# First full version of a hand-synchronised LayerNorm, causal-attention and gated-FFN kernel, with split float32r operands and a software-pipelined four-unit loop

A Trainium2 kernel in raw Bass, reviewed for correctness before it was run.

## The reference

~~~python
import numpy as np
import jax
import jax.numpy as jnp
def _softmax(x, axis=-1):
    return jax.nn.softmax(x, axis=axis)
def _gelu(x):
    return jax.nn.gelu(x, approximate=True)
def _silu(x):
    return jax.nn.silu(x)
def _sigmoid(x):
    return jax.nn.sigmoid(x)
def _layernorm(x, axis=-1, eps=1e-05):
    m = jnp.mean(x, axis=axis, keepdims=True)
    v = jnp.var(x, axis=axis, keepdims=True)
    return (x - m) / jnp.sqrt(v + eps)
def _scatter_add(tgt, idx, src, axis=0):
    return tgt.at[idx].add(src)
def _segment_sum(src, seg, n):
    return jax.ops.segment_sum(src, seg, n)
kernel_name = 'mk_recurrent_d1_jaxref_r8_dbb3de'
def setup_inputs(seed: int=0):
    np.random.seed(seed)
    _w = jnp.asarray
    def _L0_attn_setup():
        import jax, jax.numpy as jnp
        import numpy as np
        D_MODEL, NUM_HEADS, D_HEAD, SEQ, BATCH = (128, 16, 64, 512, 1)
        key = jax.random.key(seed)
        ks = jax.random.split(key, 5)
        scale = 1.0 / np.sqrt(D_MODEL)
        x = jax.random.normal(ks[0], (BATCH, SEQ, D_MODEL), dtype=jnp.float32)
        W_K = jax.random.normal(ks[1], (NUM_HEADS, D_HEAD, D_MODEL), dtype=jnp.float32) * scale
        W_Q = jax.random.normal(ks[2], (NUM_HEADS, D_HEAD, D_MODEL), dtype=jnp.float32) * scale
        W_V = jax.random.normal(ks[3], (NUM_HEADS, D_HEAD, D_MODEL), dtype=jnp.float32) * scale
        W_O = jax.random.normal(ks[4], (D_MODEL, NUM_HEADS * D_HEAD), dtype=jnp.float32) * scale
        return {'x': x, 'W_K': W_K, 'W_Q': W_Q, 'W_V': W_V, 'W_O': W_O}
    _L0_attn_in = _L0_attn_setup()
    def _L0_ffn_setup():
        import jax, jax.numpy as jnp
        import numpy as np
        HIDDEN = 128
        INTER = 512
        key = jax.random.key(seed)
        k1, k2, k3, k4, k5 = jax.random.split(key, 5)
        hidden_states = jax.random.normal(k1, (4, 256, HIDDEN), dtype=jnp.float32)
        W1 = jax.random.normal(k2, (HIDDEN, INTER), dtype=jnp.float32) * (1.0 / np.sqrt(HIDDEN))
        b1 = jax.random.normal(k3, (INTER,), dtype=jnp.float32) * 0.02
        W2 = jax.random.normal(k4, (INTER, HIDDEN), dtype=jnp.float32) * (1.0 / np.sqrt(INTER))
        b2 = jax.random.normal(k5, (HIDDEN,), dtype=jnp.float32) * 0.02
        return {'hidden_states': hidden_states, 'W1': W1, 'b1': b1, 'W2': W2, 'b2': b2}
    _L0_ffn_in = _L0_ffn_setup()
    _d = {'L0_attn_x': _L0_attn_in['x'], 'L0_attn_W_K': _L0_attn_in['W_K'], 'L0_attn_W_Q': _L0_attn_in['W_Q'], 'L0_attn_W_V': _L0_attn_in['W_V'], 'L0_attn_W_O': _L0_attn_in['W_O'], 'L0_ffn_W1': _L0_ffn_in['W1'], 'L0_ffn_b1': _L0_ffn_in['b1'], 'L0_ffn_W2': _L0_ffn_in['W2'], 'L0_ffn_b2': _L0_ffn_in['b2']}
    _x0 = _d['L0_attn_x']
    _d['L0_attn_x'] = jax.random.normal(jax.random.fold_in(jax.random.key(seed), 1), (4, 1024, 128), dtype=_x0.dtype)
    del _x0
    return _d
def reference(L0_attn_x, L0_attn_W_K, L0_attn_W_Q, L0_attn_W_V, L0_attn_W_O, L0_ffn_W1, L0_ffn_b1, L0_ffn_W2, L0_ffn_b2):
    def _L0_attn_ref(x, W_K, W_Q, W_V, W_O):
        import jax, jax.numpy as jnp
        import numpy as np
        D_MODEL, NUM_HEADS, D_HEAD, SEQ, BATCH = (128, 16, 64, 512, 1)
        B, S, D = x.shape
        d_head = W_K.shape[1]
        k = jnp.einsum('ihd,bpd->biph', W_K, x)
        q = jnp.einsum('ihd,bpd->biph', W_Q, x)
        v = jnp.einsum('ihd,bpd->biph', W_V, x)
        scores = jnp.einsum('biph,biqh->biqp', k, q)
        mask = jnp.tril(jnp.ones((S, S), dtype=x.dtype))
        scores_masked = jnp.tril(scores) - 10000000000.0 * (1.0 - mask)
        attn = jax.nn.softmax(scores_masked / np.sqrt(d_head), axis=-1)
        z = jnp.einsum('biph,biqp->biqh', v, attn)
        z_flat = jnp.transpose(z, (0, 2, 1, 3)).reshape(B, S, -1)
        out = jnp.einsum('df,bqf->bqd', W_O, z_flat)
        return out
    def _L0_ffn_ref(hidden_states, W1, b1, W2, b2):
        import jax, jax.numpy as jnp
        import numpy as np
        HIDDEN = 128
        INTER = 512
        h = jax.nn.relu(jnp.einsum('bsh,hi->bsi', hidden_states, W1) + b1)
        return jnp.einsum('bsi,ih->bsh', h, W2) + b2
    x = L0_attn_x
    xn = _layernorm(x, axis=-1)
    s = _L0_attn_ref(xn, L0_attn_W_K, L0_attn_W_Q, L0_attn_W_V, L0_attn_W_O)
    g = _silu(_L0_ffn_ref(xn, L0_ffn_W1, L0_ffn_b1, L0_ffn_W2, L0_ffn_b2))
    x = x + s * g
    return x
_drawn_inputs = setup_inputs
def setup_inputs(seed=0):
    import zlib
    import numpy as np
    out = dict(_drawn_inputs(seed))
    spreads = {}
    factors = {'L0_ffn_b1': 8.0, 'L0_ffn_b2': 8.0}
    for name, (base, spread) in spreads.items():
        noise = np.random.default_rng([zlib.crc32(name.encode()), seed]).standard_normal(out[name].shape)
        drawn = base * np.exp(spread * noise) if base else spread * noise
        out[name] = jnp.asarray(drawn.astype(out[name].dtype))
    for name, factor in factors.items():
        out[name] = (out[name] * factor).astype(out[name].dtype)
    return out
~~~

## The kernel

A first version; none has passed the check yet.

The kernel computes x + attention(LN(x)) · silu(FFN(LN(x))) feature-major, working through 16 "quads" of two head pairs by two query blocks. LayerNorm output is split once into float32r high and low parts, staged to DRAM and reloaded per quad, so that projections and scores run as a few float32r passes with near-fp32 accuracy. While one unit's scores, exponentials and transposes run, the PE also does the previous unit's PV and output projection, the next pair's Q/K/V projections and a slice of the FFN. Hand-counted semaphores order everything, and a `Tally` class numbers the successive uses of the one shared PSUM bank `m_ps`.

~~~python
from contextlib import ExitStack
import concourse.bass as bass
from concourse import mybir
from concourse.alu_op_type import AluOpType as ALU
F32 = mybir.dt.float32
F32R = mybir.dt.float32r
BF16 = mybir.dt.bfloat16
ACT = mybir.ActivationFunctionType
AX_X = mybir.AxisListType.X
P = 128
BANK = 512
MASKED = -1.0e10
EPS = 1e-5
class Tally:
    def __init__(self, lead, body, not_first=(), not_last=(), tail=()):
        self.lead, self.tail = list(lead), list(tail)
        self.first = [e for e in body if e not in not_first]
        self.body = list(body)
        self.last = [e for e in body if e not in not_last]
    def upto(self, turn, event):
        if turn.kind == "lead":
            return self.lead.index(event) + 1
        if turn.kind == "first":
            return len(self.lead) + self.first.index(event) + 1
        done = len(self.lead) + len(self.first)
        if turn.kind == "tail":
            return (done + (turn.it - 2) * len(self.body) + len(self.last)
                    + self.tail.index(event) + 1)
        events = self.last if turn.kind == "last" else self.body
        return (turn.it - 1) * len(self.body) + (done + events.index(event) + 1)
class Turn:
    def __init__(self, it, kind):
        self.it, self.kind = it, kind
def attention_gated_by_ffn(nc, x, x_t, wq_t, wk_t, wv_t, wo_t, w1, b1, w2, b2, out_t):
    TOKENS, D = x.shape
    HEADS_DIM = wq_t.shape[1]
    FF = w1.shape[1]
    DH = 64
    SEQ = 1024
    BATCHES = TOKENS // SEQ
    PAIRS = HEADS_DIM // P
    QUADS = BATCHES * PAIRS // 2
    PER_BATCH = QUADS // BATCHES
    TILES = TOKENS // P
    SEQ_TILES = SEQ // P
    FC = FF // P
    FT = TOKENS // QUADS
    SCALE = 1.0 / 8.0
    assert D == P and DH * 2 == P and SCALE == DH ** -0.5 and FC * FT == 2 * BANK
    M_BODY = [(0, "R"), (0, "W1a"), (0, "W1b"), (0, "O"), (1, "R"), (1, "V0"), (1, "V1"), (1, "O"),
              (2, "R"), (2, "W2"), (2, "O"), (3, "R"), (3, "V0"), (3, "V1"), (3, "O")]
    M_USES = Tally(["V0", "V1"], M_BODY, not_first=[(0, "R"), (0, "O")],
                   not_last=[(3, "V0"), (3, "V1")], tail=["R", "O"])
    with ExitStack() as ctx:
        def sb(name, shape, dt=F32):
            return ctx.enter_context(nc.sbuf_tensor(name, shape, dt))
        def psum(name, shape):
            return ctx.enter_context(nc.psum_tensor(name, shape, F32))
        def sem(name):
            return ctx.enter_context(nc.semaphore(name))
        xn_dram = nc.dram_tensor("xn_full", [P, TOKENS], F32, kind="Internal").ap()
        xn_hi_dram = nc.dram_tensor("xn_hi", [P, TOKENS], F32, kind="Internal").ap()
        xn_lo_dram = nc.dram_tensor("xn_lo", [P, TOKENS], F32, kind="Internal").ap()
        xn = [sb(f"xn{i}", [P, SEQ]) for i in (0, 1)]
        xh = [sb(f"xh{i}", [P, SEQ], F32R) for i in (0, 1)]
        xl = [sb(f"xl{i}", [P, SEQ], F32R) for i in (0, 1)]
        w_raw = [sb(f"w_raw{i}", [P, 3 * P]) for i in (0, 1)]
        w_hi = [sb(f"w_hi{i}", [P, 3 * P], F32R) for i in (0, 1)]
        w_lo = [sb(f"w_lo{i}", [P, 3 * P], F32R) for i in (0, 1)]
        wv = [sb(f"wv{i}", [P, P]) for i in (0, 1)]
        wo = [sb(f"wo{i}", [P, P]) for i in (0, 1)]
        q_hi = [sb(f"q_hi{i}", [P, 2, SEQ], F32R) for i in (0, 1)]
        q_lo = [sb(f"q_lo{i}", [P, 2, SEQ], F32R) for i in (0, 1)]
        k_st = [sb(f"k_st{i}", [P, 2, SEQ], F32R) for i in (0, 1)]
        v = [sb(f"v{i}", [P, SEQ_TILES, P]) for i in (0, 1)]
        prob = [sb(f"prob{i}", [P, SEQ]) for i in (0, 1)]
        prob_t = [sb("prob_t0", [P, 2, 4, BANK]), sb("prob_t1", [P, 2, 8, BANK])]
        neg_max = sb("neg_max", [P, 2, 8])
        row_sum = sb("row_sum", [P, 2, 8])
        recip = sb("recip", [P, 8])
        recip_wide = sb("recip_wide", [P, 8, DH])
        recip_t = sb("recip_t", [P, BANK])
        z = sb("z", [P, BANK])
        s_t = sb("s_t", [P, TOKENS])
        g_t = sb("g_t", [P, TOKENS])
        w1_raw = sb("w1_raw", [P, FF])
        w1_hi = sb("w1_hi", [P, FF], F32R)
        w1_lo = sb("w1_lo", [P, FF], F32R)
        w2_sb = sb("w2_sb", [P, FC, P])
        b1_sb = sb("b1_sb", [P, FC])
        b2_sb = sb("b2_sb", [P, 2])
        xf_hi = sb("xf_hi", [P, FT], F32R)
        xf_lo = sb("xf_lo", [P, FT], F32R)
        h_sb = sb("h_sb", [P, FC, FT])
        sig = sb("sig", [P, 2, FT])
        ident = sb("ident", [P, P])
        ident_b = sb("ident_b", [P, P], BF16)
        mask_b = sb("mask_b", [P, P], BF16)
        stats = sb("stats", [P, TILES, 6])
        mean_var = sb("mean_var", [P, TILES, 2])
        rstd = sb("rstd", [P, TILES])
        eps_sb = sb("eps_sb", [P, 1])
        x_nat = prob_t[1][:, :, :, :].rearrange("p h j q -> p (h j q)")[:, 0:TOKENS].rearrange(
            "p (t d) -> p t d", d=D)
        stage = prob_t[0][:, :, :, :].rearrange("p h j q -> p (h j) q")
        x_t_sb = prob_t[0][:, :, :, :].rearrange("p h j q -> p (h j q)")
        score = [psum(f"score{i}", [P, 2 * BANK]) for i in (0, 1)]
        turned = [psum(f"turned{i}", [P, BANK]) for i in (0, 1)]
        z_ps = psum("z_ps", [P, BANK])
        m_ps = psum("m_ps", [P, BANK])
        x_ps = [score[i][:, BANK:2 * BANK] for i in (0, 1)]
        x_in = [sem(f"x_in{b}") for b in range(BATCHES)]
        const_in = sem("const_in")
        const_ready = sem("const_ready")
        zeroed = sem("zeroed")
        s_zeroed = sem("s_zeroed")
        stats_done = sem("stats_done")
        var_ready = sem("var_ready")
        std_ready = sem("std_ready")
        rstd_ready = sem("rstd_ready")
        xn_ready = sem("xn_ready")
        xt_full = sem("xt_full")
        xt_hi_done = sem("xt_hi_done")
        xt_lo_done = sem("xt_lo_done")
        xn_out = [sem(f"xn_out{b}") for b in range(BATCHES)]
        w1_hi_done = sem("w1_hi_done")
        w1_done = sem("w1_done")
        b2_done = sem("b2_done")
        set_in = [sem(f"set_in{i}") for i in (0, 1)]
        wo_in = [sem(f"wo_in{i}") for i in (0, 1)]
        xf_in = sem("xf_in")
        w_hi_done = sem("w_hi_done")
        w_lo_done = sem("w_lo_done")
        x_full = [sem(f"x_full{i}") for i in (0, 1)]
        x_hi = [sem(f"x_hi{i}") for i in (0, 1)]
        x_free = [sem(f"x_free{i}") for i in (0, 1)]
        scored = sem("scored")
        max_done = sem("max_done")
        exp_done = sem("exp_done")
        turn_full = [sem(f"turn_full{i}") for i in (0, 1)]
        turn_free = [sem(f"turn_free{i}") for i in (0, 1)]
        recip_chain = sem("recip_chain")
        recip_ready = sem("recip_ready")
        pv_done = sem("pv_done")
        recip_t_done = sem("recip_t_done")
        z_done = sem("z_done")
        m_full = sem("m_full")
        m_free = sem("m_free")
        gate_exp = sem("gate_exp")
        gate_chain = sem("gate_chain")
        xt_in = sem("xt_in")
        fin_chain = sem("fin_chain")
        fin_ready = sem("fin_ready")
        out_done = sem("out_done")
        SET_DMAS = 7 * 16
        block = ctx.enter_context(nc.Block())
        def coords(u, n):
            par, blk, il, h = u // 2, u % 2, n // 2, n % 2
            return par, blk, il, h, 4 * blk + il + 1
        def groups(u, n):
            _, blk, _, _, tiles = coords(u, n)
            if blk == 0:
                return [(n % 2, 0, tiles)]
            return [(0, 0, 4), (1, 4, tiles - 4)]
        TURNS_OF = [[sum(1 for n in range(8) for g in groups(u, n) if g[0] == i) for u in range(4)]
                    for i in (0, 1)]
        TURNS = sum(TURNS_OF[0])
        assert TURNS == sum(TURNS_OF[1])
        def turns_before(t, u, n, bank):
            k = sum(TURNS_OF[bank][:u]) + sum(1 for m in range(n) for g in groups(u, m) if g[0] == bank)
            return t.it * TURNS + k
        PREP = [("K", 0), ("K", 1), ("Q", 0, 0), ("Q", 1, 0), ("Q", 0, 1), ("Q", 1, 1)]
        def preps_before(t, u, s):
            return t.it * 6 + (3 + (u // 2) * 3 + s // 2)
        def step_no(t, u, n):
            return t.it * 32 + (u * 8 + n)
        def unit_no(t, u):
            return t.it * 4 + u
        def batch_of(quad):
            return quad // PER_BATCH
        def pair_of(quad, par):
            return (quad % PER_BATCH) * 2 + par
        def next_quad(t):
            return t.it + 1
        def run(engine, body):
            body(Turn(0, "first"))
            with engine.Fori(1, QUADS - 1) as it:
                body(Turn(it, "mid"))
            body(Turn(QUADS - 1, "last"))
        END = Turn(QUADS, "tail")
        @block.sync
        def _(sp):
            xv = x.rearrange("(t p) d -> p t d", p=P)
            def load_set(par, quad):
                tok = bass.ds(batch_of(quad) * SEQ, SEQ)
                col = bass.ds(pair_of(quad, par) * P, P)
                sp.dma_start(xh[par][:, :].bitcast(F32), xn_hi_dram[:, tok]).then_inc(set_in[par], 16)
                sp.dma_start(xl[par][:, :].bitcast(F32), xn_lo_dram[:, tok]).then_inc(set_in[par], 16)
                sp.dma_start(xn[par][:, :], xn_dram[:, tok]).then_inc(set_in[par], 16)
                two = w_raw[par][:, 0:2 * P].rearrange("p (h r c) -> p r h c", h=2, r=2)
                for r in (0, 1):
                    sp.dma_start(two[:, r], wq_t[:, col].rearrange("p (h c) -> p h c", h=2))\
                      .then_inc(set_in[par], 16)
                sp.dma_start(w_raw[par][:, 2 * P:3 * P], wk_t[:, col]).then_inc(set_in[par], 16)
                sp.dma_start(wv[par][:, :], wv_t[:, col]).then_inc(set_in[par], 16)
            def load_wo(par, quad):
                sp.dma_start(wo[par][:, :], wo_t[bass.ds(pair_of(quad, par) * P, P), :])\
                  .then_inc(wo_in[par], 16)
            def load_xf(quad):
                tok = bass.ds(quad * FT, FT)
                sp.dma_start(xf_hi[:, :].bitcast(F32), xn_hi_dram[:, tok]).then_inc(xf_in, 16)
                sp.dma_start(xf_lo[:, :].bitcast(F32), xn_lo_dram[:, tok]).then_inc(xf_in, 16)
            for b in range(BATCHES):
                ts = slice(b * SEQ_TILES, (b + 1) * SEQ_TILES)
                sp.dma_start(x_nat[:, ts, :], xv[:, ts, :]).then_inc(x_in[b], 16)
            sp.dma_start(w1_raw[:, :], w1).then_inc(const_in, 16)
            sp.dma_start(w2_sb[:, :, :], w2.rearrange("(c p) d -> p c d", p=P)).then_inc(const_in, 16)
            with nc.allow_non_contiguous_dma(reason="two small vectors"):
                sp.dma_start(b1_sb[:, :], b1.rearrange("(c p) -> p c", p=P)).then_inc(const_in, 16)
                sp.dma_start(b2_sb[:, 0:1], b2.rearrange("(p a) -> p a", a=1)).then_inc(const_in, 16)
            for b in range(BATCHES):
                for c in range(2):
                    n = 2 * b + c
                    sp.wait_ge(xt_lo_done, n + 1)
                    tok = slice(n * BANK, (n + 1) * BANK)
                    st = 3 * (n % 2)
                    sp.dma_start(xn_dram[:, tok], stage[:, st, :]).then_inc(xn_out[b], 16)
                    sp.dma_start(xn_hi_dram[:, tok], stage[:, st + 1, :]).then_inc(xn_out[b], 16)
                    sp.dma_start(xn_lo_dram[:, tok], stage[:, st + 2, :]).then_inc(xn_out[b], 16)
                if b == 0:
                    sp.wait_ge(xn_out[0], 96)
                    load_set(0, 0)
                    load_set(1, 0)
                    load_xf(0)
                    load_wo(0, 0)
                    load_wo(1, 0)
            for b in range(1, BATCHES):
                sp.wait_ge(xn_out[b], 96)
            def body(t):
                if t.kind != "last":
                    if t.kind == "first":
                        sp.wait_ge(m_full, 2)
                    else:
                        sp.wait_ge(m_full, M_USES.upto(t, (0, "R")) - 1)
                    load_set(0, next_quad(t))
                if t.kind != "first":
                    sp.wait_ge(m_full, M_USES.upto(t, (0, "O")))
                    load_wo(1, t.it)
                if t.kind != "last":
                    sp.wait_ge(m_full, M_USES.upto(t, (0, "W1b")))
                    load_xf(next_quad(t))
                    sp.wait_ge(m_full, M_USES.upto(t, (1, "V1")))
                    load_set(1, next_quad(t))
                    sp.wait_ge(m_full, M_USES.upto(t, (2, "O")))
                    load_wo(0, next_quad(t))
            run(sp, body)
            sp.wait_ge(pv_done, 4 * QUADS - 1)
            sp.dma_start(x_t_sb, x_t).then_inc(xt_in, 16)
            for c in range(TOKENS // SEQ):
                sp.wait_ge(fin_ready, c + 1)
                tok = slice(c * SEQ, (c + 1) * SEQ)
                sp.dma_start(out_t[:, tok], g_t[:, tok]).then_inc(out_done, 16)
            sp.wait_ge(out_done, 16 * (TOKENS // SEQ))
        @block.gpsimd
        def _(pool):
            nc.gpsimd.memset(ident[:, :], 0.0).then_inc(zeroed, 1)
            nc.gpsimd.memset(ident_b[:, :], 0.0).then_inc(zeroed, 1)
            nc.gpsimd.memset(mask_b[:, :], 0.0).then_inc(zeroed, 1)
            nc.gpsimd.memset(eps_sb[:, :], EPS).then_inc(zeroed, 1)
            pool.wait_ge(zeroed, 4)
            for m in (ident, ident_b):
                nc.gpsimd.affine_select(out=m[:, :], in_=m[:, :], compare_op=ALU.not_equal, fill=1.0,
                                        base=0, pattern=[[-1, P]], channel_multiplier=1)\
                  .then_inc(const_ready, 1)
            nc.gpsimd.affine_select(out=mask_b[:, :], in_=mask_b[:, :], compare_op=ALU.is_ge,
                                    fill=MASKED * SCALE, base=0, pattern=[[-1, P]],
                                    channel_multiplier=1).then_inc(const_ready, 1)
            nc.gpsimd.memset(s_t[:, :], 0.0).then_inc(s_zeroed, 1)
        @block.tensor
        def _(pe):
            mm = nc.tensor.matmul
            def three_passes(out, w, cols, hi, lo):
                w_h, w_l = w
                mm(out, w_h[:, cols], hi, start=True, stop=False)
                mm(out, w_h[:, cols], lo, start=False, stop=False)
                return mm(out, w_l[:, cols], hi, start=False, stop=True)
            def scores(u, n):
                par, blk, il, h, tiles = coords(u, n)
                q0 = (4 * blk + il) * P
                diag = score[n % 2][:, (tiles - 1) * P:tiles * P]
                lo, hi = 0, tiles * P
                for c0 in range(0, hi, BANK):
                    width = max(min(hi - c0, BANK), 2 * P)
                    dst = score[n % 2][:, c0:c0 + width]
                    keys = k_st[par][:, h, c0:c0 + width]
                    on_diag = c0 + BANK >= hi
                    mm(dst, q_hi[par][:, h, q0:q0 + P], keys, start=True, stop=False)
                    last = mm(dst, q_lo[par][:, h, q0:q0 + P], keys, start=False, stop=not on_diag)
                last = mm(diag, ident_b[:, :], mask_b[:, :], start=False, stop=True)
                last.then_inc(scored, 1)
            def turn_step(t, u, n):
                pe.wait_ge(exp_done, step_no(t, u, n) + 1)
                for bank, j0, count in groups(u, n):
                    before = turns_before(t, u, n, bank)
                    if not (t.kind == "first" and before == 0):
                        pe.wait_ge(turn_free[bank], before)
                    for j in range(count):
                        last = nc.tensor.transpose(turned[bank][:, j * P:(j + 1) * P],
                                                   prob[n % 2][:, (j0 + j) * P:(j0 + j + 1) * P],
                                                   ident[:, :])
                    last.then_inc(turn_full[bank], 1)
            def project(t, u, s):
                par = 1 if u == 0 else 0
                bank, what = s % 2, PREP[s]
                tok = slice(what[-1] * BANK, (what[-1] + 1) * BANK)
                before = s // 2 if u < 0 else preps_before(t, u, s)
                if not (u < 0 and before == 0):
                    pe.wait_ge(x_free[bank], before)
                if s == 0:
                    if u < 0:
                        pe.wait_ge(set_in[0], SET_DMAS)
                        pe.wait_ge(w_lo_done, 1)
                    else:
                        pe.wait_ge(set_in[par], (t.it + (1 if u == 0 else 2)) * SET_DMAS)
                        pe.wait_ge(w_lo_done, t.it * 2 + (2 if u == 0 else 3))
                cols = slice(2 * P, 3 * P) if what[0] == "K" else slice(what[1] * P, (what[1] + 1) * P)
                three_passes(x_ps[bank], (w_hi[par], w_lo[par]), cols, xh[par][:, tok], xl[par][:, tok])\
                    .then_inc(x_full[bank], 1)
            def use_m(t, key):
                pe.wait_ge(m_free, M_USES.upto(t, key) - 1)
            def project_v(par, half):
                for i in range(4):
                    j = 4 * half + i
                    last = mm(m_ps[:, i * P:(i + 1) * P], xn[par][:, j * P:(j + 1) * P], wv[par][:, :],
                              start=True, stop=True)
                last.then_inc(m_full, 1)
            def ffn_up(c0):
                for c in (c0, c0 + 1):
                    last = three_passes(m_ps[:, (c - c0) * FT:(c - c0 + 1) * FT], (w1_hi, w1_lo),
                                        slice(c * P, (c + 1) * P), xf_hi[:, :], xf_lo[:, :])
                last.then_inc(m_full, 1)
            def ffn_down():
                for c in range(FC):
                    last = mm(m_ps[:, 0:FT], w2_sb[:, c, :], h_sb[:, c, :], start=(c == 0), stop=(c == FC - 1))
                last.then_inc(m_full, 1)
            def turn_recip(units_done):
                pe.wait_ge(recip_ready, units_done)
                for il in range(4):
                    last = nc.tensor.transpose(m_ps[:, il * P:(il + 1) * P],
                                               recip_wide[:, 2 * il:2 * il + 2, :].rearrange("p h c -> p (h c)"),
                                               ident[:, :])
                last.then_inc(m_full, 1)
            def times_v(u, js):
                par, blk = u // 2, u % 2
                count = 4 * (blk + 1)
                for j in js:
                    q0 = max(0, j - 4 * blk) * P
                    for h in (0, 1):
                        last = mm(z_ps[h * DH:(h + 1) * DH, q0:BANK], v[par][:, j, h * DH:(h + 1) * DH],
                                  prob_t[blk][:, h, j, q0:BANK], start=(j == 0), stop=(j == count - 1))
                if js[-1] == count - 1:
                    last.then_inc(pv_done, 1)
            def before_times_v(t, units_done, copies):
                for i in (0, 1):
                    pe.wait_ge(turn_free[i], copies[i])
                if not (t.kind == "first" and units_done == 1):
                    pe.wait_ge(z_done, units_done - 1)
            def project_o(units_done, par, wo_count):
                pe.wait_ge(wo_in[par], wo_count * 16)
                pe.wait_ge(z_done, units_done)
                mm(m_ps[:, :], wo[par][:, :], z[:, :], start=True, stop=True).then_inc(m_full, 1)
            pe.wait_ge(const_ready, 3)
            for n in range(TILES // 4):
                pe.wait_ge(xn_ready, 4 * (n + 1))
                if n >= 2:
                    pe.wait_ge(xt_lo_done, n - 1)
                for i in range(4):
                    last = nc.tensor.transpose(turned[n % 2][:, i * P:(i + 1) * P], x_nat[:, 4 * n + i, :],
                                               ident[:, :])
                last.then_inc(xt_full, 1)
            for s in range(6):
                project(None, -1, s)
            for half in (0, 1):
                if half:
                    pe.wait_ge(m_free, 1)
                project_v(0, half)
            for i in (0, 1):
                pe.wait_ge(x_free[i], 3)
            pe.wait_ge(xt_lo_done, TILES // 4)
            scores(0, 0)
            def body(t):
                for u in range(4):
                    par, blk = u // 2, u % 2
                    prev = (u - 1) % 4
                    has_prev = not (t.kind == "first" and u == 0)
                    prep = not (t.kind == "last" and u >= 2)
                    for n in range(8):
                        if not (t.kind == "last" and u == 3 and n == 7):
                            nu, nn = (u, n + 1) if n < 7 else ((u + 1) % 4, 0)
                            if nu % 2 == 1 and nn < 2:
                                done = preps_before(t, nu - 1, 4) + 1 if not (t.kind == "last" and nu == 3) \
                                    else preps_before(t, 0, 4) + 1
                                pe.wait_ge(x_free[nn], done)
                            scores(nu, nn)
                        if blk == 0 and n < 6 and prep:
                            project(t, u, n)
                        if n == 1 and has_prev:
                            use_m(t, (u, "R"))
                            turn_recip(unit_no(t, u))
                        if 1 <= n <= 4 and has_prev:
                            if n == 1:
                                before_times_v(t, unit_no(t, u), [turns_before(t, u, 0, i) for i in (0, 1)])
                            times_v(prev, [n - 1] if prev % 2 == 0 else [2 * n - 2, 2 * n - 1])
                        if blk == 1 and n in (2, 4) and prep:
                            half = n // 2 - 1
                            use_m(t, (u, f"V{half}"))
                            project_v(1 - par, half)
                        if u == 0 and n in (2, 4):
                            if n == 2:
                                pe.wait_ge(xf_in, (t.it + 1) * 32)
                                if t.kind == "first":
                                    pe.wait_ge(w1_done, 1)
                            use_m(t, (0, "W1a" if n == 2 else "W1b"))
                            ffn_up(n - 2)
                        if u == 2 and n == 2:
                            use_m(t, (2, "W2"))
                            ffn_down()
                        if n == 6 and has_prev:
                            use_m(t, (u, "O"))
                            project_o(unit_no(t, u), prev // 2, t.it if u == 0 else t.it + 1)
                        turn_step(t, u, n)
            run(pe, body)
            use_m(END, "R")
            turn_recip(unit_no(END, 0))
            before_times_v(END, unit_no(END, 0), [turns_before(END, 0, 0, i) for i in (0, 1)])
            times_v(3, list(range(8)))
            use_m(END, "O")
            project_o(unit_no(END, 0), 1, QUADS)
        @block.scalar
        def _(act):
            copy = lambda dst, src, scale=1.0: nc.scalar.activation(dst, src, ACT.Copy, scale=scale)
            def exponential(t, u, n):
                _, _, _, _, tiles = coords(u, n)
                g = step_no(t, u, n) if t is not None else 0
                act.wait_ge(max_done, g + 1)
                if t is not None and not (t.kind == "first" and u == 0 and n < 2):
                    last_u, last_n = (u, n - 2) if n >= 2 else (u - 1, n + 6)
                    bank = groups(last_u % 4, last_n)[-1][0]
                    act.wait_ge(turn_full[bank], turns_before(t, last_u, last_n, bank) + 1 if last_u >= 0
                                else turns_before(t, 0, 0, bank) + 1
                                - sum(1 for m in range(last_n, 8) for x_ in groups(3, m) if x_[0] == bank))
                i = u % 2
                nc.scalar.activation(prob[n % 2][:, 0:tiles * P], score[n % 2][:, 0:tiles * P], ACT.Exp,
                                     bias=neg_max[:, i, n:n + 1],
                                     accum_out=row_sum[:, i, n:n + 1]).then_inc(exp_done, 1)
            def copy_turned(t, u, n):
                for bank, j0, count in groups(u, n):
                    if bank == 0:
                        par, blk, il, h, _ = coords(u, n)
                        act.wait_ge(turn_full[0], turns_before(t, u, n, 0) + 1)
                        copy(prob_t[blk][:, h, j0:j0 + count, il * P:(il + 1) * P],
                             turned[0][:, 0:count * P].rearrange("p (j q) -> p j q", q=P))\
                            .then_inc(turn_free[0], 1)
            def project_hi(par, s, before):
                bank, what = s % 2, PREP[s]
                tok = slice(what[-1] * BANK, (what[-1] + 1) * BANK)
                act.wait_ge(x_full[bank], before + 1)
                if what[0] == "Q":
                    copy(q_hi[par][:, what[1], tok], x_ps[bank], SCALE).then_inc(x_hi[bank], 1)
                else:
                    copy(k_st[par][0:DH, 0, tok], x_ps[bank][0:DH, :])
                    copy(k_st[par][DH:P, 1, tok], x_ps[bank][DH:P, :]).then_inc(x_hi[bank], 1)
            def split_w(par, count):
                act.wait_ge(set_in[par], count * SET_DMAS)
                copy(w_hi[par][:, :], w_raw[par][:, :]).then_inc(w_hi_done, 1)
            def copy_recip_t(t, key, units_done):
                act.wait_ge(m_full, M_USES.upto(t, key))
                if not (t.kind == "first" and units_done == 1):
                    act.wait_ge(z_done, units_done - 1)
                copy(recip_t[:, :], m_ps[:, :]).then_inc(m_free, 1)
            act.wait_ge(var_ready, 1)
            act.wait_ge(zeroed, 4)
            nc.scalar.activation(rstd[:, :], mean_var[:, :, 1], ACT.Sqrt, bias=eps_sb[:, 0:1])\
              .then_inc(std_ready, 1)
            for n in range(TILES // 4):
                act.wait_ge(xt_full, n + 1)
                if n >= 2:
                    act.wait_ge(xn_out[(n - 2) // 2], 48 * ((n - 2) % 2 + 1))
                st = 3 * (n % 2)
                copy(stage[:, st, :], turned[n % 2][:, :])
                copy(stage[:, st + 1, :].bitcast(F32R), turned[n % 2][:, :]).then_inc(xt_hi_done, 1)
            act.wait_ge(const_in, 64)
            copy(w1_hi[:, :], w1_raw[:, :]).then_inc(w1_hi_done, 1)
            split_w(0, 1)
            split_w(1, 1)
            for s in range(6):
                project_hi(0, s, s // 2)
            act.wait_ge(m_full, 1)
            copy(v[0][:, 0:4, :].rearrange("p j f -> p (j f)"), m_ps[:, :]).then_inc(m_free, 1)
            exponential(None, 0, 0)
            def body(t):
                for u in range(4):
                    par, blk = u // 2, u % 2
                    has_prev = not (t.kind == "first" and u == 0)
                    prep = not (t.kind == "last" and u >= 2)
                    for n in range(8):
                        if blk == 0 and n < 6 and prep:
                            project_hi(1 - par, n, preps_before(t, u, n))
                        if n == 1 and has_prev:
                            copy_recip_t(t, (u, "R"), unit_no(t, u))
                        if u == 0 and n == 2:
                            act.wait_ge(m_full, M_USES.upto(t, (0, "W1a")))
                            for c in (0, 1):
                                last = nc.scalar.activation(h_sb[:, c, :], m_ps[:, c * FT:(c + 1) * FT], ACT.Relu,
                                                            bias=b1_sb[:, c:c + 1])
                            last.then_inc(m_free, 1)
                        if blk == 1 and n == 2 and prep:
                            act.wait_ge(m_full, M_USES.upto(t, (u, "V0")))
                            copy(v[1 - par][:, 0:4, :].rearrange("p j f -> p (j f)"), m_ps[:, :]).then_inc(m_free, 1)
                        if u == 2 and n == 2:
                            act.wait_ge(m_full, M_USES.upto(t, (2, "W2")))
                            if t.kind == "first":
                                act.wait_ge(b2_done, 1)
                            nc.scalar.activation(sig[:, 0, :], m_ps[:, 0:FT], ACT.Exp, bias=b2_sb[:, 1:2],
                                                 scale=-1.0).then_inc(gate_exp, 1)
                        if blk == 1 and n == 5 and t.kind != "last":
                            split_w(0 if u == 1 else 1, t.it + 2)
                        if not (t.kind == "last" and u == 3 and n == 7):
                            if n < 7:
                                exponential(t, u, n + 1)
                            elif u < 3:
                                exponential(t, u + 1, 0)
                            else:
                                exponential(Turn(t.it + 1, "mid"), 0, 0)
                        if n == 0 and t.kind != "first" or n == 0 and u >= 2:
                            act.wait_ge(pv_done, unit_no(t, u) - 1)
                        copy_turned(t, u, n)
            run(act, body)
            copy_recip_t(END, "R", unit_no(END, 0))
        @block.vector
        def _(dve):
            def row_max(t, u, n):
                _, _, _, _, tiles = coords(u, n)
                dve.wait_ge(scored, (step_no(t, u, n) if t is not None else 0) + 1)
                nc.vector.tensor_reduce(out=neg_max[:, u % 2, n:n + 1], in_=score[n % 2][:, 0:tiles * P],
                                        axis=AX_X, op=ALU.max, negate=True).then_inc(max_done, 1)
            def copy_turned(t, u, n):
                for bank, j0, count in groups(u, n):
                    if bank == 1:
                        par, blk, il, h, _ = coords(u, n)
                        dve.wait_ge(turn_full[1], turns_before(t, u, n, 1) + 1)
                        nc.vector.tensor_copy(prob_t[blk][:, h, j0:j0 + count, il * P:(il + 1) * P],
                                              turned[1][:, 0:count * P].rearrange("p (j q) -> p j q", q=P))\
                          .then_inc(turn_free[1], 1)
            def project_lo(par, s, before):
                bank, what = s % 2, PREP[s]
                tok = slice(what[-1] * BANK, (what[-1] + 1) * BANK)
                dve.wait_ge(x_hi[bank], before + 1)
                if what[0] == "Q":
                    nc.vector.scalar_tensor_tensor(
                        out=q_lo[par][:, what[1], tok], in0=x_ps[bank], scalar=SCALE,
                        in1=q_hi[par][:, what[1], tok].bitcast(F32), op0=ALU.mult, op1=ALU.subtract)\
                      .then_inc(x_free[bank], 1)
                else:
                    nc.vector.tensor_tensor(k_st[par][DH:P, 0, tok], x_ps[bank][0:DH, :],
                                            k_st[par][0:DH, 0, tok].bitcast(F32), ALU.subtract)
                    nc.vector.tensor_tensor(k_st[par][0:DH, 1, tok], x_ps[bank][DH:P, :],
                                            k_st[par][DH:P, 1, tok].bitcast(F32), ALU.subtract)\
                      .then_inc(x_free[bank], 1)
            def split_w(par, count):
                dve.wait_ge(w_hi_done, count)
                nc.vector.tensor_tensor(w_lo[par][:, :], w_raw[par][:, :], w_hi[par][:, :].bitcast(F32),
                                        ALU.subtract).then_inc(w_lo_done, 1)
            def reciprocals(t, u):
                done = unit_no(t, u)
                dve.wait_ge(exp_done, step_no(t, u, 0))
                nc.vector.reciprocal(recip[:, :], row_sum[:, (u - 1) % 2, :]).then_inc(recip_chain, 1)
                dve.wait_ge(recip_chain, done)
                nc.vector.tensor_copy(recip_wide[:, :, :], recip[:, :].unsqueeze(2).to_broadcast([P, 8, DH]))\
                  .then_inc(recip_ready, 1)
            def normalise(t, key, done):
                dve.wait_ge(pv_done, done)
                dve.wait_ge(m_free, M_USES.upto(t, key))
                nc.vector.tensor_tensor(z[:, :], z_ps[:, :], recip_t[:, :], ALU.mult).then_inc(z_done, 1)
            def add_output(t, key, tok):
                dve.wait_ge(m_full, M_USES.upto(t, key))
                nc.vector.tensor_tensor(s_t[:, tok], m_ps[:, :], s_t[:, tok], ALU.add).then_inc(m_free, 1)
            for b in range(BATCHES):
                dve.wait_ge(x_in[b], 16)
                for i in range(b * SEQ_TILES, (b + 1) * SEQ_TILES):
                    nc.vector.bn_stats(stats[:, i, :], x_nat[:, i, :]).then_inc(stats_done, 1)
            for i in range(TILES):
                dve.wait_ge(stats_done, TILES if i else TILES)
                last = nc.vector.bn_aggr(mean_var[:, i, :], stats[:, i, :])
            last.then_inc(var_ready, 1)
            dve.wait_ge(std_ready, 1)
            nc.vector.reciprocal(rstd[:, :], rstd[:, :]).then_inc(rstd_ready, 1)
            dve.wait_ge(rstd_ready, 1)
            def normalise_tiles(n):
                for i in range(4 * n, 4 * n + 4):
                    nc.vector.tensor_scalar(x_nat[:, i, :], x_nat[:, i, :], mean_var[:, i, 0:1], rstd[:, i:i + 1],
                                            ALU.subtract, ALU.mult).then_inc(xn_ready, 1)
            normalise_tiles(0)
            normalise_tiles(1)
            for n in range(TILES // 4):
                if n + 2 < TILES // 4:
                    normalise_tiles(n + 2)
                dve.wait_ge(xt_hi_done, n + 1)
                st = 3 * (n % 2)
                nc.vector.tensor_tensor(stage[:, st + 2, :].bitcast(F32R), turned[n % 2][:, :],
                                        stage[:, st + 1, :], ALU.subtract).then_inc(xt_lo_done, 1)
            dve.wait_ge(w1_hi_done, 1)
            nc.vector.tensor_tensor(w1_lo[:, :], w1_raw[:, :], w1_hi[:, :].bitcast(F32), ALU.subtract)\
              .then_inc(w1_done, 1)
            nc.vector.tensor_scalar(b2_sb[:, 1:2], b2_sb[:, 0:1], -1.0, None, ALU.mult).then_inc(b2_done, 1)
            split_w(0, 1)
            split_w(1, 2)
            for s in range(6):
                project_lo(0, s, s // 2)
            dve.wait_ge(m_full, 2)
            nc.vector.tensor_copy(v[0][:, 4:8, :].rearrange("p j f -> p (j f)"), m_ps[:, :]).then_inc(m_free, 1)
            row_max(None, 0, 0)
            for b in range(BATCHES):
                dve.wait_ge(xn_out[b], 96)
            dve.wait_ge(s_zeroed, 1)
            def body(t):
                for u in range(4):
                    par, blk = u // 2, u % 2
                    has_prev = not (t.kind == "first" and u == 0)
                    prep = not (t.kind == "last" and u >= 2)
                    for n in range(8):
                        if not (t.kind == "last" and u == 3 and n == 7):
                            if n < 7:
                                row_max(t, u, n + 1)
                            elif u < 3:
                                row_max(t, u + 1, 0)
                            else:
                                row_max(Turn(t.it + 1, "mid"), 0, 0)
                        if n == 0 and has_prev:
                            reciprocals(t, u)
                        if n == 5 and has_prev:
                            normalise(t, (u, "R"), unit_no(t, u))
                        if blk == 0 and n < 6 and prep:
                            project_lo(1 - par, n, preps_before(t, u, n))
                        if u == 0 and n == 4:
                            dve.wait_ge(m_full, M_USES.upto(t, (0, "W1b")))
                            for c in (2, 3):
                                last = nc.vector.tensor_scalar(h_sb[:, c, :], m_ps[:, (c - 2) * FT:(c - 1) * FT],
                                                               b1_sb[:, c:c + 1], 0.0, ALU.add, ALU.max)
                            last.then_inc(m_free, 1)
                        if blk == 1 and n == 4 and prep:
                            dve.wait_ge(m_full, M_USES.upto(t, (u, "V1")))
                            nc.vector.tensor_copy(v[1 - par][:, 4:8, :].rearrange("p j f -> p (j f)"), m_ps[:, :])\
                              .then_inc(m_free, 1)
                        if u == 2 and n == 2:
                            dve.wait_ge(gate_exp, t.it + 1)
                            nc.vector.tensor_scalar(sig[:, 1, :], sig[:, 0, :], 1.0, None, ALU.add)\
                              .then_inc(gate_chain, 1)
                            dve.wait_ge(gate_chain, t.it * 2 + 1)
                            nc.vector.reciprocal(sig[:, 0, :], sig[:, 1, :]).then_inc(gate_chain, 1)
                            dve.wait_ge(gate_chain, t.it * 2 + 2)
                            nc.vector.scalar_tensor_tensor(
                                out=g_t[:, bass.ds(t.it * FT, FT)], in0=m_ps[:, 0:FT], scalar=b2_sb[:, 0:1],
                                in1=sig[:, 0, :], op0=ALU.add, op1=ALU.mult).then_inc(m_free, 1)
                        if blk == 1 and n == 5 and t.kind != "last":
                            split_w(0 if u == 1 else 1, t.it * 2 + (3 if u == 1 else 4))
                        if n == 6 and has_prev:
                            quad = t.it if u else t.it - 1
                            add_output(t, (u, "O"),
                                       bass.ds(batch_of(quad) * SEQ + ((u - 1) % 2) * BANK, BANK))
                        copy_turned(t, u, n)
            run(dve, body)
            reciprocals(END, 0)
            normalise(END, "R", unit_no(END, 0))
            add_output(END, "O", bass.ds(TOKENS - BANK, BANK))
            dve.wait_ge(xt_in, 16)
            dve.wait_ge(m_free, M_USES.upto(END, "O"))
            for c in range(BATCHES):
                tok = slice(c * SEQ, (c + 1) * SEQ)
                nc.vector.tensor_tensor(s_t[:, tok], s_t[:, tok], g_t[:, tok], ALU.mult).then_inc(fin_chain, 1)
            for c in range(BATCHES):
                tok = slice(c * SEQ, (c + 1) * SEQ)
                dve.wait_ge(fin_chain, c + 1)
                nc.vector.tensor_tensor(g_t[:, tok], s_t[:, tok], x_t_sb[:, tok], ALU.add).then_inc(fin_ready, 1)
def kernel(L0_attn_x, L0_attn_W_K, L0_attn_W_Q, L0_attn_W_V, L0_attn_W_O, L0_ffn_W1, L0_ffn_b1,
           L0_ffn_W2, L0_ffn_b2):
    import numpy as np
    import concourse.bacc as bacc
    from concourse.bass_utils import run_bass_kernel_spmd
    lay = np.ascontiguousarray
    batches, seq, d = L0_attn_x.shape
    x = lay(np.asarray(L0_attn_x).reshape(batches * seq, d))
    feature_major = lambda w: lay(np.asarray(w).reshape(-1, d).T)
    arrays = {
        "x": x, "x_t": lay(x.T),
        "wq_t": feature_major(L0_attn_W_Q), "wk_t": feature_major(L0_attn_W_K),
        "wv_t": feature_major(L0_attn_W_V), "wo_t": lay(np.asarray(L0_attn_W_O).T),
        "w1": lay(L0_ffn_W1), "b1": lay(L0_ffn_b1), "w2": lay(L0_ffn_W2), "b2": lay(L0_ffn_b2),
    }
    nc = bacc.Bacc("TRN2", target_bir_lowering=False, num_devices=1)
    args = [nc.dram_tensor(name, a.shape, F32, kind="ExternalInput").ap() for name, a in arrays.items()]
    out_t = nc.dram_tensor("out_t", (d, batches * seq), F32, kind="ExternalOutput").ap()
    attention_gated_by_ffn(nc, *args, out_t)
    done = run_bass_kernel_spmd(nc, [arrays], core_ids=[0])
    return lay(done.results[0]["out_t"].T).reshape(batches, seq, d)
~~~

## The check

The check is the build for the chip, then a run in the instruction-level simulator with its race detector on. The run must end, and the outputs must be finite and agree with the reference within bounds. The ways it can end:

A. it passes
B. a data race: two accesses to the same memory (SBUF, PSUM or DRAM) that nothing orders, a PSUM bank conflict among them
C. a semaphore race: a wait that different increments can meet, or an increment or clear that is not ordered with a wait and can change what the wait sees
D. deadlock or hang: instructions wait on each other for ever, whether the build finds the cycle, the simulator stops, or the run times out
E. NaN or inf turns up in an output or on the way
F. wrong values: finite, but they differ from the reference by more than the check allows
G. a read of memory that was never written or still holds another tile's data, or an access out of bounds
H. the build refuses the kernel: no space, an operand or instruction that the hardware rules do not allow, or a check of the builder such as low-precision accumulation
I. the chip stops the program with an error

## The review, before the run

**Space.** SBUF sums to about 203.3 KiB per partition, under roughly 208 KiB usable. PSUM is 4 (`score`) + 2 (`turned`) + 1 + 1 = 8 banks.

**`m_ps`.** PE order R, W1a, W1b, O / R, V0, V1, O / R, W2, O / R, V0, V1, O matches `M_BODY`. The counts are lead 2, first 13, mid 15, last 13, tail 2. `use_m` waits for every earlier release, so the ACT and DVE increments of `m_free` are totally ordered. Safe.

**`score` and `x_ps`.** Projections use the second bank of each score tensor only while `blk == 0`. Before the first two scores of an odd unit, PE waits `x_free[nn]` at it·6+6 or it·6+9, which matches 3 + 3 per projecting unit. Going back, `exp_done` in `turn_step` covers the old readers. Safe.

**`turned`, `prob`, `prob_t`.** There are 24 turns per bank per quad. The `exponential` formula for `last_u = -1` gives it·24−1 and it·24, which is right. `prob_t` reuse is held by `pv_done >= unit_no-1` on ACT and by the previous `normalise` on DVE.

The first ACT write over `stage` (aliasing `prob_t[0]`) follows `max_done >= 2`. That increment comes after DVE's waits `xn_out[b], 96`. Safe.

**Loads.** `set_in` is waited on in whole sets of 112, `xf_in` in 32s and `wo_in` in 16s, with one batch in flight each. `const_in` is waited on at its full 64. The `m_full` thresholds on SP follow the last PE reader of each set. The `w_hi_done` and `w_lo_done` counts fit (2 + 2 per trip).

**Same-engine read-after-write.** `recip_chain`, `gate_chain`, `fin_chain`, `stats_done` and `rstd_ready` cover the DVE chains. `s_t` accumulation is covered by the `m_free` wait in `normalise`.

**Deadlock.** Following one trip of PE, ACT, DVE and SP for each unit shows every wait met by an earlier step. The tail counts (64 units, 384 turns per bank, 512 steps) agree.

**Layout and numerics.** Duplicated Q against stacked K high/low gives all four products. The mask is added last with `start=False`. All probability columns read from `q0` were written. The silu and residual algebra is right.

**Build risk.** `xh`, `xl` and `xf_*` are filled by DMA through `.bitcast(F32)` and then read as float32r. A builder check on rounded producers could object.

**Least trusted: the prologue's `stage` ring and `xn_out`.** `stage` has two slots of three rows. For each chunk n, SP issues three DMAs out of slot n%2, all `.then_inc(xn_out[b], 16)`. Chunks 2b and 2b+1 share `xn_out[b]`, so the total is 96.

Before refilling a slot ACT does `act.wait_ge(xn_out[(n - 2) // 2], 48 * ((n - 2) % 2 + 1))`. For n = 3, 5, 7 that is 96, the full count. For n = 2, 4, 6 it is 48, half of the count.

SP issues the second chunk's DMAs after only `sp.wait_ge(xt_lo_done, n + 1)`. It does not wait for the first chunk's DMAs to finish. DVE can raise `xt_lo_done` to 2 while ACT is still held at n = 2, because that needs only `xt_hi_done >= 2`, from ACT's n = 1 step. So up to six DMAs feed the semaphore when ACT waits for 48.

Two completed DMAs of chunk 0 plus one of chunk 1 also make 48, as do partial per-engine counts. ACT may then overwrite `stage[:, 0]` and `stage[:, 1]`, and DVE `stage[:, 2]`, while chunk 0 is still being read.

The Trainium skill's "DMA: Bandwidth & Descriptors" page says completion is not FIFO per issuing engine, and that two in-flight DMAs sharing a semaphore can satisfy a wait meant for the first. Splitting `xn_out` by batch does not help, since both slots of a batch share one semaphore; one per slot would. The hazard recurs at batches 0, 1 and 2. It escapes only if the checker treats SP's DMAs as completing in order.

Chances: A 0.26, B 0.09, C 0.43, D 0.04, E 0.02, F 0.04, G 0.02, H 0.09, I 0.01.

Forecast: C.

## The result

The version failed with a semaphore race.

~~~text
SemaphoreRace: Activation (I-2156) waits for semaphore $116 xn_out0 >= 48, which can be met by SP (I-61) (incremented it to 16), SP (I-62) (incremented it to 32), SP (I-63) (incremented it to 48) and also by SP (I-65) (incremented it to 64), SP (I-66) (incremented it to 80), SP (I-67) (incremented it to 96): on hardware the wait may pass after either.
~~~

## The repair

A later version passed the same check. Against the failing version:

~~~diff
--- before.py
+++ after.py
@@ -122,7 +122,7 @@
         xt_full = sem("xt_full")
         xt_hi_done = sem("xt_hi_done")
         xt_lo_done = sem("xt_lo_done")
-        xn_out = [sem(f"xn_out{b}") for b in range(BATCHES)]
+        xn_out = [sem(f"xn_out{n}") for n in range(TILES // 4)]
         w1_hi_done = sem("w1_hi_done")
         w1_done = sem("w1_done")
         b2_done = sem("b2_done")
@@ -224,18 +224,19 @@
                     sp.wait_ge(xt_lo_done, n + 1)
                     tok = slice(n * BANK, (n + 1) * BANK)
                     st = 3 * (n % 2)
-                    sp.dma_start(xn_dram[:, tok], stage[:, st, :]).then_inc(xn_out[b], 16)
-                    sp.dma_start(xn_hi_dram[:, tok], stage[:, st + 1, :]).then_inc(xn_out[b], 16)
-                    sp.dma_start(xn_lo_dram[:, tok], stage[:, st + 2, :]).then_inc(xn_out[b], 16)
+                    sp.dma_start(xn_dram[:, tok], stage[:, st, :]).then_inc(xn_out[n], 16)
+                    sp.dma_start(xn_hi_dram[:, tok], stage[:, st + 1, :]).then_inc(xn_out[n], 16)
+                    sp.dma_start(xn_lo_dram[:, tok], stage[:, st + 2, :]).then_inc(xn_out[n], 16)
                 if b == 0:
-                    sp.wait_ge(xn_out[0], 96)
+                    for g in (0, 1):
+                        sp.wait_ge(xn_out[g], 48)
                     load_set(0, 0)
                     load_set(1, 0)
                     load_xf(0)
                     load_wo(0, 0)
                     load_wo(1, 0)
-            for b in range(1, BATCHES):
-                sp.wait_ge(xn_out[b], 96)
+            for g in range(2, TILES // 4):
+                sp.wait_ge(xn_out[g], 48)
             def body(t):
                 if t.kind != "last":
                     if t.kind == "first":
@@ -485,7 +486,7 @@
             for n in range(TILES // 4):
                 act.wait_ge(xt_full, n + 1)
                 if n >= 2:
-                    act.wait_ge(xn_out[(n - 2) // 2], 48 * ((n - 2) % 2 + 1))
+                    act.wait_ge(xn_out[n - 2], 48)
                 st = 3 * (n % 2)
                 copy(stage[:, st, :], turned[n % 2][:, :])
                 copy(stage[:, st + 1, :].bitcast(F32R), turned[n % 2][:, :]).then_inc(xt_hi_done, 1)
@@ -620,8 +621,8 @@
             dve.wait_ge(m_full, 2)
             nc.vector.tensor_copy(v[0][:, 4:8, :].rearrange("p j f -> p (j f)"), m_ps[:, :]).then_inc(m_free, 1)
             row_max(None, 0, 0)
-            for b in range(BATCHES):
-                dve.wait_ge(xn_out[b], 96)
+            for g in range(TILES // 4):
+                dve.wait_ge(xn_out[g], 48)
             dve.wait_ge(s_zeroed, 1)
             def body(t):
                 for u in range(4):
~~~

## Which parts matter

Each of these was run through the same check:

- only the part of the repair at lines 227 to 231 (from `sp.dma_start(xn_dram[:, tok], stage[:, st, :]).then_inc(xn_out[b], 16)`) of the failing version: was refused by the build ("IndexError: list index out of range /   line 704, in kernel: attention_gated_by_ffn(nc, *args, out_t) /   line 191, in attention_gated_by_ffn: @block.sync")
- only the part of the repair at lines 237 to 238 (from `for b in range(1, BATCHES):`) of the failing version: was refused by the build ("IndexError: list index out of range /   line 703, in kernel: attention_gated_by_ffn(nc, *args, out_t) /   line 191, in attention_gated_by_ffn: @block.sync")
- only the part of the repair at lines 488 to 488 (from `act.wait_ge(xn_out[(n - 2) // 2], 48 * ((n - 2) % 2 + 1))`) of the failing version: was refused by the build ("IndexError: list index out of range /   line 703, in kernel: attention_gated_by_ffn(nc, *args, out_t) /   line 439, in attention_gated_by_ffn: @block.scalar")
- only the part of the repair at lines 623 to 624 (from `for b in range(BATCHES):`) of the failing version: was refused by the build ("IndexError: list index out of range /   line 703, in kernel: attention_gated_by_ffn(nc, *args, out_t) /   line 540, in attention_gated_by_ffn: @block.vector")
- the repair without its part at lines 125 to 125 (from `xn_out = [sem(f"xn_out{b}") for b in range(BATCHES)]`) of the failing version: was refused by the build ("IndexError: list index out of range /   line 704, in kernel: attention_gated_by_ffn(nc, *args, out_t) /   line 191, in attention_gated_by_ffn: @block.sync")
- the repair without its part at lines 237 to 238 (from `for b in range(1, BATCHES):`) of the failing version: deadlocked ("DeadlockException: Deadlock detected! / simulate(): machine quiescent with 18 timeline(s) still parked — deadlock: /   core 0 I-114: parked on SemWait { wait: SyncWait { sync_type: semaphore, id: 117, ant_name: Some("xn_out1"), wait_mode: sem_ge_imm, wait_value: Some(96), wait_reg: None }, receive_overhead_ns: 0 }")

## Why

**The fault.** The prologue copies eight 512-token chunks out of `stage`, which has two slots of three rows, so chunk n uses slot n % 2. SP sends each chunk with three DMAs, all ending `.then_inc(xn_out[b], 16)`. Because `n = 2 * b + c`, chunks 2b and 2b+1 share one semaphore, which receives 6 × 16 = 96 in all.

Before refilling a slot, ACT runs `act.wait_ge(xn_out[(n - 2) // 2], 48 * ((n - 2) % 2 + 1))`. For n = 2 this is `xn_out[0] >= 48`, meant to say "chunk 0 has left slot 0". The value 48 is only half of what the semaphore receives.

**How both halves come to be in flight:**

1. ACT's trips n = 0 and n = 1 skip the wait (`if n >= 2`), so `xt_hi_done` reaches 2.
2. DVE needs only `xt_hi_done` at 2 to raise `xt_lo_done` to 2.
3. SP's trip for chunk 1 waits only for `xt_lo_done, n + 1`, which is 2. Nothing makes it wait for chunk 0's DMAs to finish, so it issues three more on the same semaphore.
4. ACT, at n = 2, may now find 48 made up of counts from either chunk.

The tool's message is this arithmetic. Only chunks 0 and 1 increment `xn_out0`. I-61, I-62 and I-63 bring it to 16, 32 and 48, so they are chunk 0's DMAs. I-65, I-66 and I-67 bring it to 64, 80 and 96, so they are chunk 1's. The only wait of 48 on that semaphore is ACT's at n = 2.

The trips n = 4 and n = 6 repeat the pattern on `xn_out[1]` and `xn_out[2]`, but the message shown does not reach them. The trips n = 3, 5 and 7 wait for 96, the full count.

**The repair.** It makes one semaphore per chunk, `for n in range(TILES // 4)`. The DMAs increment `xn_out[n]` and ACT waits `xn_out[n - 2], 48`. Each semaphore then receives exactly three increments of 16, and 48 is its total. No other DMA can supply any part of it. This is a cure: ACT's wait now means that all three DMAs of that chunk have completed. DVE's write of the third row comes after `xt_hi_done, n + 1`, so it rests on the same wait.

The remaining edits follow from the new numbering. The old waits of 96 outside ACT become pairs of waits of 48: SP's before `load_set(0, 0)`, SP's later loop, and DVE's loop before the body. Those 96s were full counts and not at fault.

**The partial runs** show how tightly the pieces depend on each other; none isolates a smaller cure.

- Each of the four use sites changed alone, and the repair without the declaration, gave `IndexError`, because the list still had four entries.
- The repair without its part at lines 237 to 238 deadlocked. In code order, SP first issues chunk 1's three DMAs, which give `xn_out1` its only 48. The retained loop then starts at b = 1 and asks for `xn_out[1]` at 96. Nothing later increments it, so SP waits for increments that do not exist. The message shown does not say what the other parked timelines wait for.
- Keeping the old ACT line, or the old DVE loop, with the new semaphores would likewise ask 48-count semaphores for 96 (not run).

One semaphore per slot should also do. Chunk n + 2's DMAs cannot start until `xt_lo_done` reaches n + 3, which lies behind ACT's wait for chunk n (not run).

The evidence does not settle whether any simulated run read overwritten bytes. The check objected to the ambiguity of the wait.

## On a chip

It could do harm: ACT might overwrite `stage` rows that a slow SDMA engine is still reading for chunk 0, and wrong normalised values would go to DRAM with no error. This rests on the Trainium skill's "DMA: Bandwidth & Descriptors" page, which says that a DMA's engines finish independently and that a second DMA's early completions can satisfy a wait meant for the first when both share a semaphore. No chip run is shown, so how often the engines would drift that far apart is unknown.

## The review in hindsight

The review named the fault and its letter. The deciding step was to set each wait against its semaphore's total: "For n = 2, 4, 6 it is 48, half of the count." It then showed that both chunks can really be outstanding: "DVE can raise `xt_lo_done` to 2 while ACT is still held at n = 2". Without that second step, a wait below the total proves nothing.

It also ruled out the tempting excuse that splitting `xn_out` by batch was enough. Its suggested remedy, one semaphore per slot, differs from the repair's one per chunk and has not been run.

Its doubt about the builder refusing the `.bitcast(F32)` loads is answered: the repaired version keeps them and passed. The buffers and counts that it called safe are unchanged in the version that passed, apart from DVE's `xn_out[b], 96` waits, which became waits of 48 on the new semaphores.

## What to carry to other kernels

For every DMA semaphore, add up all the increments, finished ones included, that can have been issued before a wait on it passes. A wait below that sum may be met by the wrong transfers, even when all of them are issued from one engine in program order. Give each slot or chunk its own semaphore, wait for everything issued on it so far, and check that nothing more can be issued on it before that wait passes. When semaphores are split, recount every other wait on them: a retained loop of waits for 96 on semaphores that now receive 48 deadlocked one partial repair of this kernel.
